# A change to a kernel

A Trainium2 kernel in raw Bass. Each change is traced through the code before it is run; then its result is given, and at the end why.

## The inputs

The reference program's inputs, by name, type and shape:

~~~text
L0_attn_x: float32 [8, 256, 128]
L0_attn_Wqkv: float32 [128, 384]
L0_attn_bqkv: float32 [384]
L0_attn_Wout: float32 [128, 128]
L0_attn_bout: float32 [128]
L0_attn_omega: float32 [2, 16, 8, 32]
L0_attn_quad_nodes: float32 [2]
L0_attn_quad_weights: float32 [2]
L0_ffn_wqkv: float32 [2, 128, 1536]
L0_ffn_q_scale: float32 [2, 64]
L0_ffn_k_scale: float32 [2, 64]
L0_ffn_wo: float32 [2, 512, 128]
L0_ffn_ln_g: float32 [2, 128]
L0_ffn_ln_b: float32 [2, 128]
L0_ffn_w1: float32 [2, 128, 682]
L0_ffn_b1: float32 [2, 682]
L0_ffn_w2: float32 [2, 341, 128]
L0_ffn_b2: float32 [2, 128]
~~~

## The kernel

This version passes the check below. Parts that the changes do not touch are left out, as marked.

~~~python
from contextlib import ExitStack
import concourse.bass as bass
import numpy as np
from concourse import mybir
P = 128
F32 = mybir.dt.float32
BF16 = mybir.dt.bfloat16
ALU = mybir.AluOpType
ACT = mybir.ActivationFunctionType
AXX = mybir.AxisListType.X
BATCH, SEQ, CH = 8, 256, 128
TILES = BATCH * SEQ // P
UPS = SEQ // P
DEPTH = 2
A_HEADS, A_DIM, A_M, A_R = 16, 8, 32, 2
A_FEAT = A_R * A_M
PAIRS = A_HEADS // 2
GROUPS = 2
GH = A_HEADS // GROUPS
GROWS = GH * A_DIM + GH
CLIP = 20.0
HEADS, DIM, WIN = 8, 64, 64
INNER = HEADS * DIM
HP = HEADS // 2
QK_SCALE = -8.0
KEYS = 2 * WIN
VCOL = DIM + 1
MASKED = 1e30
HID = CH * 4 * 2 // 3
HCH = -(-HID // P)
HLAST = HID - (HCH - 1) * P
EPS = 1e-5
def shape_constants():
    half = np.arange(0, DIM, 2, dtype=np.float32)
    inv_freq = (np.float32(1.0) / np.float32(10000.0) ** (half / np.float32(DIM))).astype(np.float32)
    t = np.arange(SEQ, dtype=np.float32)
    freqs = t[:, None] * inv_freq[None, :]
    base = ((half + np.float32(0.4 * DIM)) / np.float32(1.4 * DIM)).astype(np.float32)
    power = (t - SEQ // 2) / np.float32(WIN // 2)
    scale = base[None, :] ** power[:, None]
    cos, sin = np.cos(freqs), np.sin(freqs)
    cos, sin = np.concatenate([cos, cos], 1), np.concatenate([-sin, sin], 1)
# ... lines 43 to 45 left out
    rot = rot.reshape(2, UPS, P, 2, DIM).transpose(0, 2, 1, 3, 4).astype(np.float32)
    q = np.arange(WIN)[:, None] + WIN
    k = np.arange(KEYS)[None, :]
    seen = (k <= q) & (q <= k + WIN)
    mask = np.where(seen, 0.0, MASKED)
    first = np.where(seen & (k >= WIN), 0.0, MASKED)
    masks = np.stack([np.concatenate([first, mask]), np.concatenate([mask, mask])], 1)
    s = np.arange(P)
    causal = (s[:, None] <= s[None, :]).astype(np.float32)
    owner = (s[:, None] // A_DIM == np.arange(A_HEADS)[None, :]).astype(np.float32)
    node = ((s[:, None] // A_M) % A_R == np.arange(A_R)[None, :]).astype(np.float32)
# ... lines 57 to 61 left out
def build(nc, x, Wqkv, bqkv, Wout, bout, omega, nodes, weights, wqkv, q_scale, k_scale, wo, ln_g, ln_b,
          w1, b1, w2, b2, c_rot_cos, c_rot_sin, c_masks, c_ident, c_causal, c_owner, c_node, out):
    with ExitStack() as ctx:
        def sb(name, shape, dt=F32):
            return ctx.enter_context(nc.sbuf_tensor(name, shape, dt))
        def sem(name):
            return ctx.enter_context(nc.semaphore(name))
        x1 = sb("x1", [P, TILES, CH])
        xc = sb("xc", [P, TILES, CH])
        ident = sb("ident", [P, P])
# ... lines 72 to 83 left out
        omega_rows = sb("omega_rows", [P, A_R, A_M])
        omega_pad = sb("omega_pad", [P, A_HEADS, A_FEAT])
        quad = sb("quad", [P, 2, A_R])
        quad_t = sb("quad_t", [P, 8, A_R])
# ... lines 88 to 93 left out
        x_rstd = sb("x_rstd", [P, TILES])
        st6 = sb("st6", [P, 2, UPS, 6])
        st2 = sb("st2", [P, 2, UPS, 2])
        rstd = sb("rstd", [P, 2, UPS])
        a_ss = sb("a_ss", [P, UPS * 2 * A_HEADS])
        a_rn = sb("a_rn", [P, UPS * 2 * A_HEADS])
        xn = sb("xn", [P, UPS, CH])
        xnT = sb("xnT", [P, SEQ])
        a_qkv = sb("a_qkv", [P, UPS, 3 * CH])
        a_sq = sb("a_sq", [P, UPS, 2 * CH])
        a_qkn = sb("a_qkn", [P, UPS, 2 * CH])
        a_qkT = sb("a_qkT", [P, 2, SEQ])
        a_exp = sb("a_exp", [P, 2, 2, SEQ])
        a_qf = sb("a_qf", [P, 2, SEQ])
        a_kz = sb("a_kz", [P, 2, 2, SEQ])
        a_S = sb("a_S", [P, 2, SEQ + P])
        a_vz = sb("a_vz", [P, UPS, GROUPS, GH * (GROWS + A_DIM)])
        a_oT = sb("a_oT", [GROWS, GROUPS, SEQ])
        a_den = sb("a_den", [P, 2, UPS * GROUPS * GH])
        a_o = sb("a_o", [P, UPS, CH])
        a_oT2 = sb("a_oT2", [P, SEQ])
        a_y = sb("a_y", [P, UPS, CH])
        b_wqkv = sb("b_wqkv", [P, 3 * INNER])
        b_wo = sb("b_wo", [P, HP, CH])
        qk_scale = sb("qk_scale", [P, 2, DIM])
        t_cos = sb("t_cos", [P, UPS, 2, DIM])
        t_sin = sb("t_sin", [P, UPS, 2, DIM])
        hT = sb("hT", [P, WIN + SEQ + 1])
        b_x = sb("b_x", [P, CH])
        b_sq = sb("b_sq", [P, 2 * INNER])
        b_ss = sb("b_ss", [P, 2 * HEADS])
        b_rn = sb("b_rn", [P, 2 * HEADS])
        b_qk_rot = sb("b_qk_rot", [P, 2 * INNER])
        b_ra = sb("b_ra", [P, 2 * INNER])
# ... lines 128 to 155 left out
        wide = [ctx.enter_context(nc.psum_tensor(f"wide{i}", [P, 1024], F32)) for i in range(3)]
        bank = [ctx.enter_context(nc.psum_tensor(f"bank{i}", [P, 512], F32)) for i in range(2)]
# ... lines 158 to 162 left out
        zeroed = sem("zeroed")
# ... lines 164 to 179 left out
        den_ready = sem("den_ready")
# ... lines 181 to 187 left out
        vz_ready = sem("vz_ready")
        aqkn_ready = sem("aqkn_ready")
        aqkT_ps = sem("aqkT_ps")
        aqkT_sb = sem("aqkT_sb")
# ... lines 192 to 194 left out
        aS_ps = sem("aS_ps")
        aS_diag = sem("aS_diag")
        aS_off = sem("aS_off")
        av_done = sem("av_done")
        aoT_sb = sem("aoT_sb")
        ao_ps = sem("ao_ps")
        ao_ready = sem("ao_ready")
# ... lines 202 to 252 left out
        CONST_LOADS = 15
        ATTN_LOADS = 4
        FFN_LOADS = 13
        TABLE_OPS = 3 * UPS
        STEPS_B = TILES
        STEPS_C = BATCH
        block = ctx.enter_context(nc.Block())
        def xt(buf, b, u=0, n=1):
            return buf[:, bass.ds(b * UPS + u, n), :]
        def flat(t):
            return t.rearrange("p a c -> p (a c)")
        def one(buf, b, u):
            return flat(xt(buf, b, u))
        @block.sync
        def _(sp):
            xv = x.rearrange("b (u p) c -> p (b u) c", p=P)
            for part in range(4):
                lo = part * TILES // 4
                sp.dma_start(x1[:, lo:lo + TILES // 4, :], xv[:, lo:lo + TILES // 4, :]).then_inc(x_loaded, 16)
            for dst, src in ((ident, c_ident), (causal, c_causal), (owner, c_owner), (node_sel, c_node),
                             (rot_cos, c_rot_cos), (rot_sin, c_rot_sin), (masks_f, c_masks),
                             (a_wqkv, Wqkv), (a_wout, Wout)):
                sp.dma_start(dst[:], src).then_inc(const_loaded, 16)
            sp.dma_start(a_bqkv[:], bqkv.partition_broadcast(P)).then_inc(const_loaded, 16)
            sp.dma_start(a_bout[:], bout.partition_broadcast(P)).then_inc(const_loaded, 16)
            for r in range(A_R):
                sp.dma_start(omega_rows[:, r, :], omega[r].rearrange("h d m -> (h d) m")).then_inc(const_loaded, 16)
            sp.dma_start(quad[:, 0, :], nodes.partition_broadcast(P)).then_inc(const_loaded, 16)
            sp.dma_start(quad[:, 1, :], weights.partition_broadcast(P)).then_inc(const_loaded, 16)
            for l in range(DEPTH):
                if l:
                    sp.wait_ge(wo_ps, l * STEPS_B)
                    sp.wait_ge(tables_ready, l * TABLE_OPS)
                sp.dma_start(b_wqkv[:], wqkv[l]).then_inc(attn_w_loaded, 16)
                sp.dma_start(b_wo[:], wo[l].rearrange("(k p) n -> p k n", p=P)).then_inc(attn_w_loaded, 16)
                sp.dma_start(qk_scale[:, 0, :], q_scale[l].partition_broadcast(P)).then_inc(attn_w_loaded, 16)
                sp.dma_start(qk_scale[:, 1, :], k_scale[l].partition_broadcast(P)).then_inc(attn_w_loaded, 16)
                if l:
                    sp.wait_ge(xc_ready, (l + 1) * STEPS_C)
                    sp.wait_ge(fhnT_sb, l * STEPS_C)
                    sp.wait_ge(gelu_sb, l * STEPS_C)
                    sp.wait_ge(xb_ready, l * STEPS_C)
                else:
                    sp.wait_ge(zeroed, 7)
                for g in range(2):
                    sp.dma_start(c_w1[:, g, 0:HID], w1[l][:, g * HID:(g + 1) * HID]).then_inc(ffn_w_loaded, 16)
                    for c in range(HCH):
                        n = P if c < HCH - 1 else HLAST
                        at = g * HID + c * P
                        sp.dma_start(c_b1[0:n, g, c:c + 1], b1[l][at:at + n].unsqueeze(1)).then_inc(ffn_w_loaded, 16)
                sp.dma_start(c_w2[:, 0:HCH - 1, :],
                             w2[l][0:(HCH - 1) * P].rearrange("(k p) n -> p k n", p=P)).then_inc(ffn_w_loaded, 16)
                sp.dma_start(c_w2[0:HLAST, HCH - 1, :], w2[l][(HCH - 1) * P:HID]).then_inc(ffn_w_loaded, 16)
                sp.dma_start(c_b2[:], b2[l].partition_broadcast(P)).then_inc(ffn_w_loaded, 16)
                sp.dma_start(c_lg[:], ln_g[l].unsqueeze(1)).then_inc(ffn_w_loaded, 16)
                sp.dma_start(c_lb[:], ln_b[l].unsqueeze(1)).then_inc(ffn_w_loaded, 16)
            ov = out.rearrange("b (u p) c -> p (b u) c", p=P)
            for part in range(4):
                lo = part * TILES // 4
                sp.wait_ge(f_ready, part + 1)
                sp.dma_start(ov[:, lo:lo + TILES // 4, :], f_y[:, lo:lo + TILES // 4, :]).then_inc(out_stored, 16)
            sp.wait_ge(out_stored, 4 * 16)
        ZEROED = 7
        SET = UPS * GROUPS + 5
        @block.gpsimd
        def _(pool):
            G = nc.gpsimd
            for buf in (c_w1, c_w2, c_b1, a_kz, a_vz, hT, b_kz):
                G.memset(buf[:], 0.0).then_inc(zeroed, 1)
            pool.wait_ge(zeroed, ZEROED)
            for u in range(UPS):
                for g in range(GROUPS):
                    first = GH * A_DIM
                    G.memset(a_vz[:, u, g, first:first + (GH - 1) * (GROWS + 1) + 1:GROWS + 1],
                             1.0).then_inc(zeroed, 1)
            G.memset(b_v[:], 1.0).then_inc(zeroed, 1)
            G.memset(power[:, 0:1], -0.5).then_inc(zeroed, 1)
            G.memset(power[:, 1:2], 0.5).then_inc(zeroed, 1)
            G.memset(power[:, 2:3], EPS).then_inc(zeroed, 1)
            G.memset(power[:, 3:4], 0.0).then_inc(zeroed, 1)
            pool.wait_ge(zeroed, ZEROED + SET)
            def inverse_root(out, x):
                shape = list(out.shape)
                G.tensor_tensor(x, x, power[:, 2:3].broadcast_to(shape), ALU.add)
                pool.drain()
                return G.tensor_tensor(out, x, power[:, 0:1].broadcast_to(shape), ALU.pow)
            def copied(out, x, b):
                if isinstance(b, int):
                    return G.tensor_tensor(out, x, power[:, 3:4].unsqueeze(2).broadcast_to(list(out.shape)), ALU.add)
                return G.tensor_copy(out, x)
            def inverse_norm(out, x):
                G.tensor_tensor(out, x, power[:, 0:1].broadcast_to(list(out.shape)), ALU.pow)
                pool.drain()
                return G.tensor_scalar(out, out, 1e12, None, ALU.min)
            pool.wait_ge(root_in, 1)
            G.tensor_tensor(quad_t[:, 4], quad_t[:, 3], power[:, 1:2].broadcast_to([P, A_R]),
                            ALU.pow).then_inc(root_ready, 1)
            def a_rstds(i, g):
                pool.wait_ge(a_var[i], g + 1)
                inverse_root(rstd[:, i], st2[:, i, :, 1]).then_inc(a_rstd[i], 1)
            def a_head_norms(g):
                pool.wait_ge(a_ss_ready, g + 1)
                inverse_norm(a_rn[:], a_ss[:]).then_inc(a_rn_ready, 1)
            def a_step(g, front, back, back2):
                if back2:
                    a_rstds(1, g - 2)
                if front:
                    a_head_norms(g + 1)
                if back:
                    a_rstds(0, g - 1)
            for i, tiles in enumerate((slice(0, UPS), slice(UPS, TILES))):
# ... lines 364 to 374 left out
            with pool.Fori(0, DEPTH) as l:
# ... lines 376 to 378 left out
                for u in range(UPS):
                    G.tensor_tensor(t_cos[:, u], rot_cos[:, u], qk_scale[:], ALU.mult).then_inc(tables_ready, 1)
                    for half in range(2):
                        here = slice(half * DIM // 2, (half + 1) * DIM // 2)
                        there = slice((1 - half) * DIM // 2, (2 - half) * DIM // 2)
                        G.tensor_tensor(t_sin[:, u, :, here], rot_sin[:, u, :, here],
                                        qk_scale[:, :, there], ALU.mult).then_inc(tables_ready, 1)
                def taken(m, b, u):
                    pool.wait_ge(hT_ps, m)
                    copied(b_x[:].unsqueeze(1), xt(xc, b, u), b).then_inc(bx_ready, 1)
                def head_norms(m):
                    pool.wait_ge(b_ss_ready, m + 1)
                    inverse_norm(b_rn[:], b_ss[:]).then_inc(b_rn_ready, 1)
# ... lines 392 to 401 left out
                def stream_out(b):
                    copied(c_x[:], xt(xc, b, 0, UPS), b).then_inc(cx_ready, 1)
                    pool.drain()
                    G.tensor_tensor(xt(xc, b, 0, UPS), c_x[:], c_b2[:].unsqueeze(1).broadcast_to([P, UPS, CH]),
                                    ALU.add).then_inc(xb_ready, 1)
                def rstds(m):
                    pool.wait_ge(c_var, m + 1)
                    inverse_root(c_rstd[:], c_st2[:, :, 1]).then_inc(c_rstd_ready, 1)
                def c_read(m):
                    pool.wait_ge(fT_ps, m)
                    pool.wait_ge(xb_ready, m)
# ... lines 413 to 432 left out
        def _(act):
            def copy(dst, src):
                return nc.scalar.activation(dst, src, ACT.Copy)
            def same(dst, src):
                return nc.scalar.activation(dst, src, ACT.Identity)
# ... lines 438 to 441 left out
            def a_front1(g):
                act.wait_ge(xnT_ps, g + 1)
                copy(xnT[:], bank[0][:, 0:SEQ]).then_inc(xnT_sb, 1)
            def a_front2(g):
                act.wait_ge(aqkv_sb, (g + 1) * UPS)
                nc.scalar.activation(a_sq[:], a_qkv[:, :, 0:2 * CH], ACT.Square).then_inc(asq_sb, 1)
            def a_front3(g):
                act.wait_ge(aqkT_ps, g + 1)
                copy(a_qkT[:], bank[0][:].rearrange("p (a t) -> p a t", a=2)).then_inc(aqkT_sb, 1)
            def a_pair_exp(g, p):
                act.wait_ge(feat_ps, g * PAIRS + p + 1)
                at = p % 2 * 512
                nc.scalar.activation(a_exp[:, p % 2], wide[0][:, at:at + 512].rearrange("p (a t) -> p a t", a=2),
                                     ACT.Exp, bias=feat_bias[:, 0:1]).then_inc(feat_exp, 1)
            def a_pair_off(g, p):
                act.wait_ge(aS_ps, g * PAIRS + p + 1)
                copy(a_S[:, :, SEQ:SEQ + P],
                     wide[1][:, 512:512 + SEQ].rearrange("p (h t) -> p h t", t=P)).then_inc(aS_off, 1)
            def a_values(g):
                for u in range(UPS):
                    copy(a_vz[:, u].rearrange("p g (h c) -> p g h c", c=GROWS + A_DIM)[:, :, :, 0:A_DIM],
                         a_qkv[:, u, 2 * CH:3 * CH].rearrange("p (g h d) -> p g h d", g=GROUPS, d=A_DIM)
                         ).then_inc(vz_ready, 1)
            def a_step(g, front, pairs, back):
                for k in range(PAIRS):
                    if pairs:
                        a_pair_exp(g, k)
                    if k == 3 and front:
                        a_front2(g + 1)
                    if k == 0 and back or k > 0 and pairs:
                        a_pair_off(g, k - 1)
                    if k == 0 and front:
                        a_front1(g + 1)
                    if k == 1 and back:
                        act.wait_ge(av_done, g)
                        if pairs:
                            a_values(g)
                        copy(a_oT[:],
                             wide[2][0:GROWS].rearrange("p (g c) -> p g c", c=512)[:, :, 0:SEQ]).then_inc(aoT_sb, 1)
                    if k == 5 and back:
                        act.wait_ge(ao2_ps, g)
                        copy(a_oT2[:], bank[1][:, 0:SEQ]).then_inc(ao2_sb, 1)
                if front:
                    a_front3(g + 1)
            a_front1(0)
            a_front2(0)
            a_front3(0)
            act.wait_ge(zeroed, ZEROED + SET)
            act.wait_ge(prep_done, 1)
            a_values(0)
            a_step(0, True, True, False)
            with act.Fori(1, BATCH - 1) as g:
                a_step(g, True, True, True)
            a_step(BATCH - 1, False, True, True)
            a_step(BATCH, False, False, True)
            with act.Fori(0, DEPTH) as l:
                def b_shifted(m, u):
                    act.wait_ge(hT_ps, m + 1)
                    at = WIN + u * P
                    copy(hT[0:64, at:at + P], bank[0][0:64, 0:P]).then_inc(hT_sb, 1)
                    copy(hT[64:P, at + 1:at + 1 + P], bank[0][64:P, 0:P]).then_inc(hT_sb, 1)
                def b_squares(m):
                    for a in range(2):
                        here = slice(a * INNER, (a + 1) * INNER)
                        act.wait_ge(qk_ps, m * 2 + 1 + a)
                        nc.scalar.activation(b_sq[:, here], wide[1][:, here], ACT.Square).then_inc(sq_sb, 1)
                def b_values(m, u):
                    act.wait_ge(v_ps, m + 1)
                    copy(b_v[:, u, :, :, 0:DIM],
                         wide[2][:].rearrange("p (w h d) -> p w h d", w=2, h=HEADS)).then_inc(v_sb, 1)
                def b_queries_keys(m, u):
                    act.wait_ge(qkT_ps, m + 1)
                    each = wide[2][:].rearrange("p (a k t) -> p a k t", a=2, t=P)
                    copy(b_qT[:], each[:, 0]).then_inc(qT_sb, 1)
                    at = WIN + u * P
                    for hh in range(2):
                        rows = slice(64 * hh, 64 * hh + 64)
                        copy(b_kz[rows, :, hh, at:at + P], each[rows, 1]).then_inc(kz_sb, 1)
                def b_exp(m, half):
                    if half == 0:
                        act.wait_ge(mx_ready, m + 1)
                    for h in range(half * HEADS // 2, (half + 1) * HEADS // 2):
                        last = nc.scalar.activation(b_p[:, h], wide[0][:, h * KEYS:(h + 1) * KEYS], ACT.Exp,
                                                    bias=b_mx[:, h:h + 1], scale=-1.0)
                    last.then_inc(p_exp, 1)
                def b_step(m, u, ahead1, ahead2):
# ... lines 528 to 540 left out
                    act.wait_ge(oT_ps, m + 1)
                    copy(b_oT[:], bank[0][:].rearrange("p (k t) -> p k t", t=P)).then_inc(oT_sb, 1)
                m0 = l * STEPS_B
                b_shifted(m0, 0)
# ... lines 545 to 554 left out
                def c_shifted(m):
                    act.wait_ge(fT_ps, m + 1)
                    same(hT[0:64, WIN:WIN + SEQ], wide[2][0:64, 512:512 + SEQ]).then_inc(fT_sb, 1)
                    same(hT[64:P, WIN + 1:WIN + 1 + SEQ], wide[2][64:P, 512:512 + SEQ]).then_inc(fT_sb, 1)
                def c_gelus(m, first):
                    act.wait_ge(w1_gate_ps, m + 1)
                    if not first:
                        act.wait_ge(act_ready, m * HCH)
                    for c in range(HCH):
                        last = nc.scalar.activation(c_gelu[:, c], wide[1][:, c * SEQ:(c + 1) * SEQ], ACT.Gelu,
                                                    bias=c_b1[:, 1, c:c + 1])
                    last.then_inc(gelu_sb, 1)
                def c_affine(m):
                    act.wait_ge(fhnT_ps, m + 1)
                    nc.scalar.activation(c_hT[:], bank[0][:, 0:SEQ], ACT.Identity, bias=c_lb[:],
                                         scale=c_lg[:]).then_inc(fhnT_sb, 1)
                def c_step(m, ahead, first=False):
                    if ahead >= 3:
                        c_shifted(m + 3)
                    if ahead >= 1:
                        c_gelus(m + 1, first)
                    if ahead >= 2:
                        c_affine(m + 2)
# ... lines 578 to 588 left out
        def _(dve):
            V = nc.vector
            def mult(out, a, b):
                return V.tensor_tensor(out, a, b, ALU.mult)
            def stats(tiles, st6, st2, own=True):
                if own:
                    dve.drain()
                for i, t in enumerate(tiles):
                    V.bn_stats(st6[:, i], t)
                dve.drain()
                for i in range(len(tiles)):
                    last = V.bn_aggr(st2[:, i], st6[:, i])
                return last
            def normalised(out, t, i, st2, rstd):
                return V.tensor_scalar(out, t, st2[:, i, 0:1], rstd[:, i:i + 1], ALU.subtract, ALU.mult)
            def then(ins):
                ins.then_inc(prep_dve, 1)
                prep_count[0] += 1
                dve.wait_ge(prep_dve, prep_count[0])
            prep_count = [0]
            dve.wait_ge(const_loaded, CONST_LOADS * 16)
            V.tensor_scalar(quad_t[:, 0], quad[:, 1], 1.0 / A_M, 2.0 ** -63, ALU.mult, ALU.max).then_inc(quad_logs_in, 1)
            V.tensor_copy(masks[:], masks_f[:].unsqueeze(2).broadcast_to([P, 2, 4, KEYS])).then_inc(masks_ready, 1)
            V.tensor_copy(ident_bf[:], ident[:]).then_inc(masks_ready, 1)
            then(V.tensor_scalar(quad_t[:, 2], quad[:, 1], 0.0, None, ALU.is_gt))
            V.tensor_scalar(quad_t[:, 3], quad[:, 0], 0.0, 2.0, ALU.max, ALU.mult).then_inc(root_in, 1)
            dve.wait_ge(root_ready, 1)
            then(mult(omega_rows[:], omega_rows[:], quad_t[:, 4].unsqueeze(2).broadcast_to([P, A_R, A_M])))
# ... lines 617 to 625 left out
            then(V.tensor_scalar(quad_t[:, 7, 0:1], feat_bias[:, 1:2], -CLIP, None, ALU.add))
            V.tensor_scalar(quad_t[:, 7, 1:2], feat_bias[:, 1:2], CLIP, None, ALU.add).then_inc(feat_bias_ready, 1)
            then(mult(feat_sel[:, 0], quad_t[:, 2], node_sel[:]))
            then(V.tensor_reduce(out=feat_sel[:, 1, 0:1], in_=feat_sel[:, 0], axis=AXX, op=ALU.add))
            dve.wait_ge(feat_ends_exp, 1)
            then(mult(feat_ends[:], feat_ends[:], feat_sel[:, 1, 0:1].broadcast_to([P, 2])))
            V.tensor_copy(quad_t[:, 5], quad_t[:, 4]).then_inc(prep_done, 1)
            def a_front1(g):
                for u in range(UPS):
                    at = bass.ds(g * UPS + u, 1)
                    V.tensor_scalar(xn[:, u], one(x1, g, u), x_st2[:, at, 0], x_rstd[:, at],
                                    ALU.subtract, ALU.mult).then_inc(xn_ready, 1)
            def a_front2(g):
                dve.wait_ge(aqkv_ps, g + 1)
                for u in range(UPS):
                    V.tensor_tensor(a_qkv[:, u], bank[u][:, 0:3 * CH], a_bqkv[:], ALU.add).then_inc(aqkv_sb, 1)
            def a_front3(g):
                dve.wait_ge(asq_sb, g + 1)
                V.tensor_reduce(out=a_ss[:], in_=a_sq[:].rearrange("p u (h d) -> p (u h) d", d=A_DIM),
                                axis=AXX, op=ALU.add).then_inc(a_ss_ready, 1)
            def a_front3b(g):
                dve.wait_ge(a_rn_ready, g + 1)
                dve.wait_ge(aqkv_sb, (g + 1) * UPS)
                for u in range(UPS):
                    r = a_rn[:, u * 2 * A_HEADS:(u + 1) * 2 * A_HEADS].unsqueeze(2)
                    mult(a_qkn[:, u].rearrange("p (h d) -> p h d", d=A_DIM),
                         a_qkv[:, u, 0:2 * CH].rearrange("p (h d) -> p h d", d=A_DIM),
                         r.broadcast_to([P, 2 * A_HEADS, A_DIM])).then_inc(aqkn_ready, 1)
            def a_pair_clip(g, p):
                dve.wait_ge(feat_exp, g * PAIRS + p + 1)
                V.tensor_scalar(a_qf[:, p % 2], a_exp[:, p % 2, 0], feat_ends[:, 0:1], feat_ends[:, 1:2],
                                ALU.max, ALU.min).then_inc(feat_clip, 1)
                for hh in range(2):
                    rows = slice(64 * hh, 64 * hh + 64)
                    V.tensor_scalar(a_kz[rows, p % 2, hh], a_exp[rows, p % 2, 1], feat_ends[rows, 0:1],
                                    feat_ends[rows, 1:2], ALU.max, ALU.min).then_inc(feat_clip, 1)
            def a_pair_diag(g, p):
                dve.wait_ge(aS_ps, g * PAIRS + p + 1)
                mult(a_S[:, :, 0:SEQ].rearrange("p h (a t) -> p h a t", t=P),
                     wide[1][:, 0:512].rearrange("p (h a t) -> p h a t", h=2, t=P),
                     causal[:].unsqueeze(1).unsqueeze(1).broadcast_to([P, 2, 2, P])).then_inc(aS_diag, 1)
            def a_outputs(g):
                dve.wait_ge(ao_ps, g + 1)
                o_v = bank[1][:, 0:UPS * GROUPS * GROWS].rearrange("p (a c) -> p a c", c=GROWS)
                V.tensor_scalar(a_den[:, 0].rearrange("p (a h) -> p a h", h=GH), o_v[:, :, GH * A_DIM:GROWS],
                                1e-6, None, ALU.max).then_inc(den_ready, 1)
                dve.wait_ge(den_ready, g * 2 + 1)
                V.reciprocal(a_den[:, 1], a_den[:, 0]).then_inc(den_ready, 1)
                dve.wait_ge(den_ready, g * 2 + 2)
                mult(a_o[:].rearrange("p u (g h d) -> p (u g) h d", g=GROUPS, d=A_DIM),
                     o_v[:, :, 0:GH * A_DIM].rearrange("p a (h d) -> p a h d", d=A_DIM),
                     a_den[:, 1].rearrange("p (a h) -> p a h", h=GH).unsqueeze(3)
                     .broadcast_to([P, UPS * GROUPS, GH, A_DIM])).then_inc(ao_ready, 1)
            def a_projected(g):
                dve.wait_ge(ay_ps, g + 1)
                V.tensor_tensor(a_y[:], bank[1][:, 0:SEQ].rearrange("p (u c) -> p u c", u=UPS),
                                a_bout[:].unsqueeze(1).broadcast_to([P, UPS, CH]), ALU.add)
                stats([a_y[:, u] for u in range(UPS)], st6[:, 0], st2[:, 0]).then_inc(a_var[0], 1)
            def a_residual(g):
                dve.wait_ge(a_rstd[0], g + 1)
                for u in range(UPS):
                    normalised(a_y[:, u], a_y[:, u], u, st2[:, 0], rstd[:, 0])
                dve.drain()
                V.tensor_tensor(xt(x1, g, 0, UPS), xt(x1, g, 0, UPS), a_y[:], ALU.add)
                stats([one(x1, g, u) for u in range(UPS)], st6[:, 1], st2[:, 1]).then_inc(a_var[1], 1)
            def a_input2(g):
                dve.wait_ge(a_rstd[1], g + 1)
                for u in range(UPS):
                    ins = normalised(one(xc, g, u), one(x1, g, u), u, st2[:, 1], rstd[:, 1])
                ins.then_inc(xc_ready, 1)
            def a_step(g, front, pairs, back, back2):
                for k in range(PAIRS):
                    if pairs:
                        a_pair_clip(g, k)
                    if k == PAIRS - 1 and front:
                        a_front3b(g + 1)
                    if k == 0 and back or k > 0 and pairs:
                        a_pair_diag(g, k - 1)
                    if k == 0 and front:
                        a_front1(g + 1)
                    if k == 0 and back2:
                        a_residual(g - 2)
                    if k == 2 and front:
                        a_front2(g + 1)
                    if k == 2 and back2:
                        a_input2(g - 2)
                    if k == 3 and front:
                        a_front3(g + 1)
                    if k == 3 and back:
                        a_outputs(g - 1)
                    if k == 6 and back:
                        a_projected(g - 1)
# ... lines 718 to 734 left out
            with dve.Fori(0, DEPTH) as l:
                each = "p (a h d) -> p a h d"
                halves = "p (a h b d) -> p a h b d"
                def b_cosine(m, u):
                    for a in range(2):
                        dve.wait_ge(sq_sb, m * 2 + 1 + a)
                        here = slice(a * INNER, (a + 1) * INNER)
                        mult(b_ra[:, here].rearrange("p (h d) -> p h d", d=DIM),
                             wide[1][:, here].rearrange("p (h d) -> p h d", d=DIM),
                             t_cos[:, u, a].unsqueeze(1).broadcast_to([P, HEADS, DIM])).then_inc(rot_a, 1)
                def b_sine(m, u):
                    src = wide[1][:].rearrange(halves, a=2, h=HEADS, b=2)
                    dst = b_rb[:].rearrange(halves, a=2, h=HEADS, b=2)
                    for half in range(2):
                        sin = t_sin[:, u, :, half * DIM // 2:(half + 1) * DIM // 2]
                        mult(dst[:, :, :, half, :], src[:, :, :, 1 - half, :],
                             sin.unsqueeze(2).broadcast_to([P, 2, HEADS, DIM // 2])).then_inc(rot_a, 1)
                def b_squared_norms(m):
                    V.tensor_reduce(out=b_ss[:], in_=b_sq[:].rearrange("p (h d) -> p h d", d=DIM),
                                    axis=AXX, op=ALU.add).then_inc(b_ss_ready, 1)
                def b_rotated(m):
                    dve.wait_ge(rot_a, m * 4 + 4)
                    V.tensor_tensor(b_ra[:], b_ra[:], b_rb[:], ALU.add).then_inc(rot_sum, 1)
                def b_normalised(m):
                    dve.wait_ge(rot_sum, m + 1)
                    dve.wait_ge(b_rn_ready, m + 1)
                    mult(b_qk_rot[:].rearrange("p (h d) -> p h d", d=DIM), b_ra[:].rearrange("p (h d) -> p h d", d=DIM),
                         b_rn[:].unsqueeze(2).broadcast_to([P, 2 * HEADS, DIM])).then_inc(rot_ready, 1)
                def b_maximum(m):
                    dve.wait_ge(s_ps, m + 1)
                    V.tensor_reduce(out=b_mx[:], in_=wide[0][:].rearrange("p (h j) -> p h j", j=KEYS),
                                    axis=AXX, op=ALU.min).then_inc(mx_ready, 1)
                def b_weighted(m):
                    dve.wait_ge(o_ps, m + 1)
                    o_v = wide[2][:].rearrange("p (g c) -> p g c", c=512)[:, :, 0:4 * VCOL]
                    o_v = o_v.rearrange("p g (h d) -> p g h d", d=VCOL)
                    rs = b_rs[:].rearrange("p (g h) -> p g h", g=2).unsqueeze(3)
                    V.reciprocal(rs, o_v[:, :, :, DIM:VCOL]).then_inc(rs_ready, 1)
                    dve.wait_ge(rs_ready, m + 1)
                    mult(b_o[:].rearrange("p (g h) d -> p g h d", g=2), o_v[:, :, :, 0:DIM],
                         rs.broadcast_to([P, 2, HEADS // 2, DIM])).then_inc(o_ready, 1)
                def b_step(m, b, u, ahead1, ahead2):
                    dve.wait_ge(pT_ps, m + 1)
# ... lines 778 to 812 left out
                def c_stats(m):
                    dve.wait_ge(fh_ps, m + 1)
                    stats(tiles, c_st6, c_st2, own=False).then_inc(c_var, 1)
                def c_normalised(m):
                    dve.wait_ge(c_rstd_ready, m + 1)
                    for u in range(UPS):
                        normalised(c_hn[:, u], tiles[u], u, c_st2, c_rstd).then_inc(fhn_ready, 1)
                def c_gated(m):
                    dve.wait_ge(w1_ps, m + 1)
                    dve.wait_ge(gelu_sb, m + 1)
                    for c in range(HCH):
                        V.scalar_tensor_tensor(out=c_act[:, c], in0=wide[0][:, c * SEQ:(c + 1) * SEQ],
                                               scalar=c_b1[:, 0, c:c + 1], in1=c_gelu[:, c],
                                               op0=ALU.add, op1=ALU.mult).then_inc(act_ready, 1)
                def c_added(m, b):
                    dve.wait_ge(xb_ready, m + 1)
                    V.tensor_tensor(xt(xc, b, 0, UPS), xt(xc, b, 0, UPS),
                                    wide[2][:, 0:SEQ].rearrange("p (u c) -> p u c", u=UPS),
                                    ALU.add).then_inc(xc_ready, 1)
                def c_step(m, b, ahead, first=False):
                    if ahead >= 2:
                        c_normalised(m + 2)
                    if ahead >= 3:
                        c_stats(m + 3)
                    if not first:
                        dve.wait_ge(w2_ps, m + 1)
                    if ahead >= 1:
                        c_gated(m + 1)
                    if not first:
                        c_added(m, b)
# ... lines 843 to 855 left out
                def tile(buf, i):
                    return flat(buf[:, bass.ds(f * part + i, 1), :])
# ... lines 858 to 865 left out
        def _(pe):
            T = nc.tensor
            def a_front1(g):
                pe.wait_ge(xn_ready, (g + 1) * UPS)
                for u in range(UPS):
                    last = T.transpose(bank[0][:, u * P:(u + 1) * P], xn[:, u], ident[:])
                last.then_inc(xnT_ps, 1)
            def a_front2(g):
                pe.wait_ge(xnT_sb, g + 1)
                for u in range(UPS):
                    last = T.matmul(bank[u][:, 0:3 * CH], xnT[:, u * P:(u + 1) * P], a_wqkv[:], start=True, stop=True)
                last.then_inc(aqkv_ps, 1)
            def a_front3(g):
                pe.wait_ge(aqkn_ready, (g + 1) * UPS)
                for a in range(2):
                    for u in range(UPS):
                        last = T.transpose(bank[0][:, a * SEQ + u * P:a * SEQ + (u + 1) * P],
                                           a_qkn[:, u, a * CH:(a + 1) * CH], ident[:])
                last.then_inc(aqkT_ps, 1)
            def a_pair_feat(g, p):
                half = p % 2 * 512
                T.matmul(wide[0][:, half:half + 512], omega_pad[:, 2 * p:2 * p + 2, :].rearrange("p a f -> p (a f)"),
                         a_qkT[:].rearrange("p a t -> p (a t)"), start=True, stop=True).then_inc(feat_ps, 1)
            def a_pair_scores(g, p):
                pe.wait_ge(feat_clip, g * (3 * PAIRS) + 3 * p + 3)
                for hh in range(2):
                    for keys, queries, at in ((1, 1, hh * SEQ), (0, 0, hh * SEQ + P), (0, 1, 512 + hh * P)):
                        last = T.matmul(wide[1][:, at:at + P], a_kz[:, p % 2, hh, keys * P:(keys + 1) * P],
                                        a_qf[:, p % 2, queries * P:(queries + 1) * P], start=True, stop=True)
                last.then_inc(aS_ps, 1)
            def a_pair_values(g, p):
                pe.wait_ge(aS_diag, g * PAIRS + p + 1)
                pe.wait_ge(aS_off, g * PAIRS + p + 1)
                for hh in range(2):
                    grp, h = divmod(2 * p + hh, GH)
                    cols = slice(h * GROWS, (h + 1) * GROWS)
                    at = grp * 512
                    T.matmul(wide[2][0:GROWS, at:at + SEQ], a_vz[:, 0, grp, cols], a_S[:, hh, P:P + SEQ],
                             start=h == 0, stop=False)
                    last = T.matmul(wide[2][0:GROWS, at + P:at + SEQ], a_vz[:, 1, grp, cols], a_S[:, hh, 0:P],
                                    start=False, stop=h == GH - 1)
                if p == PAIRS - 1:
                    last.then_inc(av_done, 1)
            def a_turned_back(g):
                for u in range(UPS):
                    for grp in range(GROUPS):
                        at = (u * GROUPS + grp) * GROWS
                        last = T.transpose(bank[1][:, at:at + GROWS], a_oT[:, grp, u * P:(u + 1) * P],
                                           ident[0:GROWS, 0:GROWS])
                last.then_inc(ao_ps, 1)
            def a_step(g, front, pairs, back):
                for k in range(PAIRS):
                    if k == 0:
                        if back:
                            a_pair_values(g - 1, PAIRS - 2)
                        if pairs:
                            pe.wait_ge(aqkT_sb, g + 1)
                    if pairs:
                        a_pair_feat(g, k)
                    if k == 3 and back:
                        if front:
                            pe.wait_ge(aqkv_sb, (g + 2) * UPS)
                        a_turned_back(g - 1)
                    if k == 1 and back:
                        a_pair_values(g - 1, PAIRS - 1)
                    if k >= 2 and pairs:
                        if k == 2:
                            pe.wait_ge(vz_ready, (g + 1) * UPS)
                            if back:
                                pe.wait_ge(aoT_sb, g)
                        a_pair_values(g, k - 2)
                    if k == 0 and back:
                        a_pair_scores(g - 1, PAIRS - 1)
                    if k >= 1 and pairs:
                        a_pair_scores(g, k - 1)
                    if k == 0 and front:
                        a_front1(g + 1)
                    if k == 1 and front:
                        a_front2(g + 1)
                    if k == 2 and back and not pairs:
                        pe.wait_ge(aoT_sb, g)
                    if k == 4 and back:
                        pe.wait_ge(ao_ready, g)
                        for u in range(UPS):
                            last = T.transpose(bank[1][:, u * P:(u + 1) * P], a_o[:, u], ident[:])
                        last.then_inc(ao2_ps, 1)
                    if k == 5 and back:
                        pe.wait_ge(ao2_sb, g)
                        for u in range(UPS):
                            last = T.matmul(bank[1][:, u * CH:(u + 1) * CH], a_oT2[:, u * P:(u + 1) * P], a_wout[:],
                                            start=True, stop=True)
                        last.then_inc(ay_ps, 1)
                    if k == PAIRS - 1 and front:
                        a_front3(g + 1)
            pe.wait_ge(const_loaded, CONST_LOADS * 16)
            a_front1(0)
# ... lines 962 to 970 left out
            with pe.Fori(0, DEPTH) as l:
                def b_stream(m):
                    pe.wait_ge(bx_ready, m + 1)
                    T.transpose(bank[0][:, 0:P], b_x[:], ident[:]).then_inc(hT_ps, 1)
                def b_qk(m, u):
                    pe.wait_ge(hT_sb, m * 2 + 2)
                    at = WIN + u * P
                    for a in range(2):
                        T.matmul(wide[1][:, a * INNER:(a + 1) * INNER], hT[:, at:at + P],
                                 b_wqkv[:, a * INNER:(a + 1) * INNER], start=True, stop=True).then_inc(qk_ps, 1)
                def b_values(u):
                    for w in range(2):
                        at = u * P + w * WIN
                        last = T.matmul(wide[2][:, w * INNER:(w + 1) * INNER], hT[:, at:at + KEYS],
                                        b_wqkv[:, 2 * INNER:3 * INNER], start=True, stop=True)
                    last.then_inc(v_ps, 1)
                def b_turn(m):
                    pe.wait_ge(v_sb, m + 1)
                    pe.wait_ge(rot_ready, m + 1)
                    for c in range(2 * HP):
                        last = T.transpose(wide[2][:, c * P:(c + 1) * P], b_qk_rot[:, c * P:(c + 1) * P], ident[:])
                    last.then_inc(qkT_ps, 1)
                def b_scores(u):
                    kind = 0 if u == 0 else 1
                    for half in range(2):
                        T.matmul(wide[0][:, half * 512:half * 512 + 512], ident_bf[:],
                                 masks[:, kind].rearrange("p h j -> p (h j)"), start=True, stop=False)
                        for k in range(half * HP // 2, (half + 1) * HP // 2):
                            for w in range(2):
                                at = u * P + w * WIN
                                last = T.matmul(wide[0][w * WIN:(w + 1) * WIN, k * 2 * KEYS:(k + 1) * 2 * KEYS],
                                                b_qT[:, k, w * WIN:(w + 1) * WIN], b_kz[:, k, :, at:at + KEYS],
                                                start=False, stop=k % 2 == 1)
                    last.then_inc(s_ps, 1)
                def b_queries_keys_out(m):
                    pe.wait_ge(qT_sb, m + 1)
                    pe.wait_ge(kz_sb, m * 2 + 2)
# ... lines 1008 to 1061 left out
                def c_stream(m):
                    pe.wait_ge(cx_ready, m + 1)
                    for u in range(UPS):
                        last = T.transpose(wide[2][:, 512 + u * P:512 + (u + 1) * P], c_x[:, u], ident[:])
                    last.then_inc(fT_ps, 1)
                def c_back(m):
                    pe.wait_ge(fT_sb, m * 2 + 2)
                    for u in range(UPS):
                        at = WIN + u * P
                        last = T.transpose(bank[1][:, u * P:(u + 1) * P], hT[:, at:at + P], ident[:])
                    last.then_inc(fh_ps, 1)
                def c_normed(m):
                    pe.wait_ge(fhn_ready, (m + 1) * UPS)
                    for u in range(UPS):
                        last = T.transpose(bank[0][:, u * P:(u + 1) * P], c_hn[:, u], ident[:])
                    last.then_inc(fhnT_ps, 1)
                def c_hidden(m, g):
                    for c in range(HCH):
                        last = T.matmul(wide[g][:, c * SEQ:(c + 1) * SEQ], c_w1[:, g, c * P:(c + 1) * P],
                                        c_hT[:], start=True, stop=True)
                    last.then_inc(w1_gate_ps if g else w1_ps, 1)
                def c_step(m, ahead, first=False):
                    if ahead >= 1:
                        pe.wait_ge(fhnT_sb, m + 2)
# ... lines 1086 to 1121 left out
_INS = ['L0_attn_x', 'L0_attn_Wqkv', 'L0_attn_bqkv', 'L0_attn_Wout', 'L0_attn_bout', 'L0_attn_omega',
        'L0_attn_quad_nodes', 'L0_attn_quad_weights', 'L0_ffn_wqkv', 'L0_ffn_q_scale', 'L0_ffn_k_scale',
        'L0_ffn_wo', 'L0_ffn_ln_g', 'L0_ffn_ln_b', 'L0_ffn_w1', 'L0_ffn_b1', 'L0_ffn_w2', 'L0_ffn_b2']
def kernel(**inputs):
# ... lines 1126 to 1130 left out
    for name, a in [(n, inputs[n]) for n in _INS] + list(constants.items()):
        a = np.ascontiguousarray(a)
        arrays[name] = a
        args.append(nc.dram_tensor(name, a.shape, mybir.dt.from_np(a.dtype), kind="ExternalInput").ap())
    result = nc.dram_tensor("result", (BATCH, SEQ, CH), F32, kind="ExternalOutput").ap()
# ... lines 1136 to 1139 left out
~~~

## The check

Each version is built for the chip and then run in the instruction-level simulator with its race detector on. The run must end, and the outputs must be finite and agree with the reference within bounds. A version can fail by a data race, a semaphore race, a deadlock, NaN or inf, wrong values, a read of memory that it has not written, or a refusal by the build. The simulator fills memory that was never written with NaN and refuses most reads of bytes that still belong to an earlier tile.

## Change 1, to the kernel above

~~~diff
--- before.py
+++ after.py
@@ -15,9 +15,9 @@
 A_HEADS, A_DIM, A_M, A_R = 16, 8, 32, 2
 A_FEAT = A_R * A_M
 PAIRS = A_HEADS // 2
-GROUPS = 2
-GH = A_HEADS // GROUPS
-GROWS = GH * A_DIM + GH
+QUAD = 32
+GH = P // QUAD
+GROUPS = A_HEADS // GH
 CLIP = 20.0
 HEADS, DIM, WIN = 8, 64, 64
 INNER = HEADS * DIM
@@ -106,10 +106,10 @@
         a_exp = sb("a_exp", [P, 2, 2, SEQ])
         a_qf = sb("a_qf", [P, 2, SEQ])
         a_kz = sb("a_kz", [P, 2, 2, SEQ])
-        a_S = sb("a_S", [P, 2, SEQ + P])
-        a_vz = sb("a_vz", [P, UPS, GROUPS, GH * (GROWS + A_DIM)])
-        a_oT = sb("a_oT", [GROWS, GROUPS, SEQ])
-        a_den = sb("a_den", [P, 2, UPS * GROUPS * GH])
+        a_S = sb("a_S", [P, 4, 2, SEQ + P])
+        a_vz = sb("a_vz", [P, UPS, A_HEADS, QUAD])
+        a_oT = sb("a_oT", [P, GROUPS, SEQ])
+        a_den = sb("a_den", [P, 2, UPS, A_HEADS])
         a_o = sb("a_o", [P, UPS, CH])
         a_oT2 = sb("a_oT2", [P, SEQ])
         a_y = sb("a_y", [P, UPS, CH])
@@ -313,18 +313,14 @@
                 sp.dma_start(ov[:, lo:lo + TILES // 4, :], f_y[:, lo:lo + TILES // 4, :]).then_inc(out_stored, 16)
             sp.wait_ge(out_stored, 4 * 16)
         ZEROED = 7
-        SET = UPS * GROUPS + 5
+        SET = 6
         @block.gpsimd
         def _(pool):
             G = nc.gpsimd
             for buf in (c_w1, c_w2, c_b1, a_kz, a_vz, hT, b_kz):
                 G.memset(buf[:], 0.0).then_inc(zeroed, 1)
             pool.wait_ge(zeroed, ZEROED)
-            for u in range(UPS):
-                for g in range(GROUPS):
-                    first = GH * A_DIM
-                    G.memset(a_vz[:, u, g, first:first + (GH - 1) * (GROWS + 1) + 1:GROWS + 1],
-                             1.0).then_inc(zeroed, 1)
+            G.memset(a_vz[:, :, :, A_DIM:A_DIM + 1], 1.0).then_inc(zeroed, 1)
             G.memset(b_v[:], 1.0).then_inc(zeroed, 1)
             G.memset(power[:, 0:1], -0.5).then_inc(zeroed, 1)
             G.memset(power[:, 1:2], 0.5).then_inc(zeroed, 1)
@@ -455,13 +451,12 @@
                                      ACT.Exp, bias=feat_bias[:, 0:1]).then_inc(feat_exp, 1)
             def a_pair_off(g, p):
                 act.wait_ge(aS_ps, g * PAIRS + p + 1)
-                copy(a_S[:, :, SEQ:SEQ + P],
+                copy(a_S[:, p % 4, :, SEQ:SEQ + P],
                      wide[1][:, 512:512 + SEQ].rearrange("p (h t) -> p h t", t=P)).then_inc(aS_off, 1)
             def a_values(g):
                 for u in range(UPS):
-                    copy(a_vz[:, u].rearrange("p g (h c) -> p g h c", c=GROWS + A_DIM)[:, :, :, 0:A_DIM],
-                         a_qkv[:, u, 2 * CH:3 * CH].rearrange("p (g h d) -> p g h d", g=GROUPS, d=A_DIM)
-                         ).then_inc(vz_ready, 1)
+                    copy(a_vz[:, u, :, 0:A_DIM],
+                         a_qkv[:, u, 2 * CH:3 * CH].rearrange("p (h d) -> p h d", d=A_DIM)).then_inc(vz_ready, 1)
             def a_step(g, front, pairs, back):
                 for k in range(PAIRS):
                     if pairs:
@@ -476,8 +471,7 @@
                         act.wait_ge(av_done, g)
                         if pairs:
                             a_values(g)
-                        copy(a_oT[:],
-                             wide[2][0:GROWS].rearrange("p (g c) -> p g c", c=512)[:, :, 0:SEQ]).then_inc(aoT_sb, 1)
+                        copy(a_oT[:], wide[2][:].rearrange("p (g t) -> p g t", t=SEQ)).then_inc(aoT_sb, 1)
                     if k == 5 and back:
                         act.wait_ge(ao2_ps, g)
                         copy(a_oT2[:], bank[1][:, 0:SEQ]).then_inc(ao2_sb, 1)
@@ -661,21 +655,22 @@
                                     feat_ends[rows, 1:2], ALU.max, ALU.min).then_inc(feat_clip, 1)
             def a_pair_diag(g, p):
                 dve.wait_ge(aS_ps, g * PAIRS + p + 1)
-                mult(a_S[:, :, 0:SEQ].rearrange("p h (a t) -> p h a t", t=P),
+                mult(a_S[:, p % 4, :, 0:SEQ].rearrange("p h (a t) -> p h a t", t=P),
                      wide[1][:, 0:512].rearrange("p (h a t) -> p h a t", h=2, t=P),
                      causal[:].unsqueeze(1).unsqueeze(1).broadcast_to([P, 2, 2, P])).then_inc(aS_diag, 1)
             def a_outputs(g):
                 dve.wait_ge(ao_ps, g + 1)
-                o_v = bank[1][:, 0:UPS * GROUPS * GROWS].rearrange("p (a c) -> p a c", c=GROWS)
-                V.tensor_scalar(a_den[:, 0].rearrange("p (a h) -> p a h", h=GH), o_v[:, :, GH * A_DIM:GROWS],
-                                1e-6, None, ALU.max).then_inc(den_ready, 1)
-                dve.wait_ge(den_ready, g * 2 + 1)
+                o_v = [bank[u][:].rearrange("p (h c) -> p h c", c=QUAD) for u in range(UPS)]
+                for u in range(UPS):
+                    V.tensor_scalar(a_den[:, 0, u].unsqueeze(2), o_v[u][:, :, A_DIM:A_DIM + 1],
+                                    1e-6, None, ALU.max).then_inc(den_ready, 1)
+                dve.wait_ge(den_ready, g * 3 + 2)
                 V.reciprocal(a_den[:, 1], a_den[:, 0]).then_inc(den_ready, 1)
-                dve.wait_ge(den_ready, g * 2 + 2)
-                mult(a_o[:].rearrange("p u (g h d) -> p (u g) h d", g=GROUPS, d=A_DIM),
-                     o_v[:, :, 0:GH * A_DIM].rearrange("p a (h d) -> p a h d", d=A_DIM),
-                     a_den[:, 1].rearrange("p (a h) -> p a h", h=GH).unsqueeze(3)
-                     .broadcast_to([P, UPS * GROUPS, GH, A_DIM])).then_inc(ao_ready, 1)
+                dve.wait_ge(den_ready, g * 3 + 3)
+                for u in range(UPS):
+                    ins = mult(a_o[:, u].rearrange("p (h d) -> p h d", d=A_DIM), o_v[u][:, :, 0:A_DIM],
+                               a_den[:, 1, u].unsqueeze(2).broadcast_to([P, A_HEADS, A_DIM]))
+                ins.then_inc(ao_ready, 1)
             def a_projected(g):
                 dve.wait_ge(ay_ps, g + 1)
                 V.tensor_tensor(a_y[:], bank[1][:, 0:SEQ].rearrange("p (u c) -> p u c", u=UPS),
@@ -888,52 +883,51 @@
                          a_qkT[:].rearrange("p a t -> p (a t)"), start=True, stop=True).then_inc(feat_ps, 1)
             def a_pair_scores(g, p):
                 pe.wait_ge(feat_clip, g * (3 * PAIRS) + 3 * p + 3)
+                if not (p == 0 and isinstance(g, int) and g == 0):
+                    pe.wait_ge(aS_diag, g * PAIRS + p)
+                    pe.wait_ge(aS_off, g * PAIRS + p)
                 for hh in range(2):
                     for keys, queries, at in ((1, 1, hh * SEQ), (0, 0, hh * SEQ + P), (0, 1, 512 + hh * P)):
                         last = T.matmul(wide[1][:, at:at + P], a_kz[:, p % 2, hh, keys * P:(keys + 1) * P],
                                         a_qf[:, p % 2, queries * P:(queries + 1) * P], start=True, stop=True)
                 last.then_inc(aS_ps, 1)
-            def a_pair_values(g, p):
-                pe.wait_ge(aS_diag, g * PAIRS + p + 1)
-                pe.wait_ge(aS_off, g * PAIRS + p + 1)
-                for hh in range(2):
-                    grp, h = divmod(2 * p + hh, GH)
-                    cols = slice(h * GROWS, (h + 1) * GROWS)
-                    at = grp * 512
-                    T.matmul(wide[2][0:GROWS, at:at + SEQ], a_vz[:, 0, grp, cols], a_S[:, hh, P:P + SEQ],
-                             start=h == 0, stop=False)
-                    last = T.matmul(wide[2][0:GROWS, at + P:at + SEQ], a_vz[:, 1, grp, cols], a_S[:, hh, 0:P],
-                                    start=False, stop=h == GH - 1)
-                if p == PAIRS - 1:
+            def a_values(g, grp):
+                pe.wait_ge(aS_diag, g * PAIRS + 2 * grp + 2)
+                pe.wait_ge(aS_off, g * PAIRS + 2 * grp + 2)
+                for keys in range(UPS):
+                    for j in range(GH):
+                        p, hh = 2 * grp + j // 2, j % 2
+                        weights = a_S[:, p % 4, hh, P:P + SEQ] if keys == 0 else a_S[:, p % 4, hh, 0:P]
+                        last = T.matmul(wide[2][j * QUAD:(j + 1) * QUAD, grp * SEQ + keys * P:(grp + 1) * SEQ],
+                                        a_vz[:, keys, grp * GH + j], weights,
+                                        start=keys == 0, stop=keys == UPS - 1)
+                if grp == GROUPS - 1:
                     last.then_inc(av_done, 1)
             def a_turned_back(g):
+                pe.wait_ge(aoT_sb, g + 1)
                 for u in range(UPS):
                     for grp in range(GROUPS):
-                        at = (u * GROUPS + grp) * GROWS
-                        last = T.transpose(bank[1][:, at:at + GROWS], a_oT[:, grp, u * P:(u + 1) * P],
-                                           ident[0:GROWS, 0:GROWS])
+                        last = T.transpose(bank[u][:, grp * P:(grp + 1) * P], a_oT[:, grp, u * P:(u + 1) * P],
+                                           ident[:])
                 last.then_inc(ao_ps, 1)
             def a_step(g, front, pairs, back):
                 for k in range(PAIRS):
-                    if k == 0:
-                        if back:
-                            a_pair_values(g - 1, PAIRS - 2)
-                        if pairs:
-                            pe.wait_ge(aqkT_sb, g + 1)
+                    if k == 0 and pairs:
+                        pe.wait_ge(aqkT_sb, g + 1)
                     if pairs:
                         a_pair_feat(g, k)
+                    if k == 1 and back:
+                        a_values(g - 1, GROUPS - 1)
+                    if k >= 3 and k % 2 and pairs:
+                        if k == 3:
+                            pe.wait_ge(vz_ready, (g + 1) * UPS)
+                            if back:
+                                pe.wait_ge(aoT_sb, g)
+                        a_values(g, k // 2 - 1)
                     if k == 3 and back:
                         if front:
                             pe.wait_ge(aqkv_sb, (g + 2) * UPS)
                         a_turned_back(g - 1)
-                    if k == 1 and back:
-                        a_pair_values(g - 1, PAIRS - 1)
-                    if k >= 2 and pairs:
-                        if k == 2:
-                            pe.wait_ge(vz_ready, (g + 1) * UPS)
-                            if back:
-                                pe.wait_ge(aoT_sb, g)
-                        a_pair_values(g, k - 2)
                     if k == 0 and back:
                         a_pair_scores(g - 1, PAIRS - 1)
                     if k >= 1 and pairs:
@@ -942,8 +936,6 @@
                         a_front1(g + 1)
                     if k == 1 and front:
                         a_front2(g + 1)
-                    if k == 2 and back and not pairs:
-                        pe.wait_ge(aoT_sb, g)
                     if k == 4 and back:
                         pe.wait_ge(ao_ready, g)
                         for u in range(UPS):
~~~

### Trace

1. Hunks in order.
 - Constants: QUAD=32, GH=4, GROUPS=4; GROWS is gone.
 - Buffers: a_S gains a slot dimension of 4; a_vz becomes [P,2,16,32]; a_oT becomes [P,4,256]; a_den becomes [P,2,2,16].
 - Pool: SET=6, and one strided memset of ones in a_vz.
 - ACT: `a_pair_off` writes slot p%4, `a_values` uses the new layout, and the a_oT copy takes all of wide[2].
 - DVE: `a_pair_diag` writes slot p%4; `a_outputs` reads both bank[0] and bank[1], with three den_ready increments per g.
 - PE: explicit aS_diag/aS_off waits in `a_pair_scores`; per-group `a_values` into 32-partition strips of wide[2]; `a_turned_back` fills both banks and waits aoT_sb; the schedule in `a_step` moves; the `k == 2 and back and not pairs` wait is removed.

2. Space per partition: a_S goes 3072 to 12288, a_vz 10240 to 4096, a_oT 2048 to 4096, and a_den stays 256. The net is +5120 bytes. The full total cannot be formed from the printed declarations, and the growth is small.

3. Does `SET = 6` match? One a_vz memset, one b_v memset and four power memsets make 6, so zeroed ends at 13 and `pool.wait_ge(zeroed, ZEROED + SET)` can be met. The ones memset follows `pool.wait_ge(zeroed, ZEROED)`, so it cannot be overtaken by the zero fill. It writes column 8 of each head; columns 9..31 stay zero. ACT waits 13 before `a_values(0)`, and PE takes vz_ready from ACT, so every byte of a_vz is written before PE reads it.

4. Head indexing in PE `a_values`. For grp=1, j=3: p=3, hh=1, slot 3, head 7, and a_vz index 1*4+3=7. They agree. For keys=0 the weights are columns 128..383 of a_S, that is (keys 0, queries 0) then (keys 0, queries 1), 256 wide. For keys=1 they are columns 0..127, (keys 1, queries 1), into output columns grp*256+128 onward. The score layout `(1, 1, hh * SEQ), (0, 0, hh * SEQ + P), (0, 1, 512 + hh * P)` matches.

5. Do the start flags clear a live partial sum? Groups 0 and 1 share wide[2]'s first bank, 2 and 3 its second. For grp 0, keys=0 starts at quadrants 0, 1, 2, 3 in turn. The Trainium skill's PSUM page says a start clears the bits of the whole bank, but only on the quadrants written, and that groups in different quadrants of one bank are independent. So j=1's start leaves j=0 alone, and keys=1 adds onto columns 128..255. Group 1's start then clears group 0's bits, not its data, after group 0 has finished. No partial sum is lost.

6. Operand legality: K=128, M=32, N=256 or 128, output partitions starting at 0, 32, 64 and 96. The Trainium skill's TensorE page allows column tiles at exactly those starts. Each output stays in one bank (grp 1 covers columns 256..511, grp 2 covers 512..767). Different column tiles may write one bank, and all share one row tile. ACT's a_oT read covers all 128 partitions and 1024 columns, all of which the four groups write.

7. Slot reuse in a_S. PE issues scores(g,p) at k=p+1 and values for groups 0, 1, 2 at k=3, 5, 7, with group 3 at k=1 of the next step. Can diag or off overwrite a slot still being read?
 - Pair 4 (slot 0) needs group 0's read at k=3; its scores come at k=5.
 - Pair 6 (slot 2) needs group 1 at k=5; its scores come at k=7.
 - Pair 7 (slot 3) comes at the next k=0.
 - The next g's pair 0 needs group 2 at k=7; its scores come at k=1. Pair 2 needs group 3 at k=1; its scores come at k=3.

 Matmuls complete in program order, and both writers wait `aS_ps`, so every overwrite follows the read. Reads wait aS_diag and aS_off at 8g+2grp+2, the second pair of the group.

8. wide[1] reuse: the old protection sat in `a_pair_values`. Now scores(g,p) waits aS_diag and aS_off at 8g+p, exactly all earlier pairs. For g=0, p=0 both are skipped, with no earlier pair. For scores(0,7) the value is 7; for scores(1,0) it is 8. DVE reads the first bank and ACT the second, so they do not collide.

9. Does a cycle arise? Middle step g.
 - PE k=0: feat(g,0), then scores(g-1,7), which needs clip(g-1,7) and diag/off(g-1,6), all from the previous step.
 - DVE k=0: clip(g,0), then diag(g-1,7). ACT k=0: exp(g,0), then off(g-1,7).
 - PE k=1: values(g-1,3) needs those two; it raises av_done to g. Then scores(g,0) needs clip(g,0). ACT k=1 needs scores(g,0), then av_done, then gives vz_ready and aoT_sb.
 - PE k=3: feat(g,3), then values(g,0) needs vz_ready and aoT_sb=g, and also aS_diag and aS_off=8g+2, which DVE and ACT give at k=2 after scores(g,1). turned_back needs aqkv_sb from DVE k=2.
 - DVE k=3: diag(g,2) waits for scores(g,2), which PE issues after turned_back and which needs only clip(g,2) and pair 1. Then a_outputs gets ao_ps, before PE k=4 waits ao_ready.

 No edge points back. At g=0 the back parts vanish. At g=8 PE does scores(7,7), values(7,3), turned_back(7), and the wait in turned_back replaces the removed one.

10. bank[0] is newly shared by a_turned_back. Who else holds it? xnT is copied before front2 (xnT_sb); the qkv in it is read before aqkv_sb reaches (g+2)*2, awaited before turned_back. At g=7 there is no front, but the last content, qkT(7), was copied before aqkT_sb, awaited at k=0. After turned_back the next writer is front3 at k=7, behind `pe.wait_ge(ao_ready, g)` at k=4. That increment sits on the u=1 multiply only, while bank[0] is read by u=0; the VectorE queue is strict FIFO, so the u=0 read comes first.

 bank[1]: a_projected's read of the previous result precedes clip(g-1,7) on DVE, which scores(g-1,7) at k=0 awaits. That holds for g=7 and g=8 too.

11. a_outputs arithmetic. Transposing a_oT[:, grp] puts head 4grp+j at columns grp*128+32j, that is head*32+c, matching `"p (h c) -> p h c", c=QUAD`. Column 8 is the denominator, 0..7 the values. den_ready gains 2+1 per g; for g=0 the waits are 2 and 3, for g=7 they are 23 and 24. The reciprocal covers both u. Each multiply has one PSUM and one SBUF input, within the skill's limit.

12. Write-after-read elsewhere: ACT rewrites a_vz and a_oT only after av_done=g, which follows PE's reads of both in program order. feat's halves of wide[0] remain protected by the feat_clip wait two pairs earlier.

13. Left-out declarations and prep lines could name GROWS or hold a constraint; nothing printed does. No fault was found. The riskiest new access is turned_back's use of bank[0], closed by the aqkv_sb wait before it and the ao_ready wait after it; the 32-partition starts come next, closed by step 5. The forecast is a pass.

Verdict before the run: it passes the check (chance of passing: 87 in 100).

### Result

The version passed the check.

## Why change 1 passed

A near version failed with a data race:

~~~text
PsumBankConflict: PSUM bank conflict (core 0): DVE READ(wide1) and the earlier PE WRITE(wide1) both use PSUM bank 2, partitions 0-31, and nothing orders them: the earlier instruction is PE instruction #26 and engine DVE is only synchronized with PE instructions through #18.
Prior Instruction I-1728 :  PE Matmult out=[dt.float32@wide1_set+384:[[1024, 128], [1, 128]]] in=[dt.float32@a_qf_set+256:[[512, 128], [1, 128]], dt.float32@a_kz_set+768:[[1024, 128], [1, 128]]] start_tensor_calc=True stop_tensor_calc=True tile_size=(128, 128) tile_position=(0, 0) 
[cut]
~~~

From that version to this one:

~~~diff
--- before.py
+++ after.py
@@ -884,4 +884,7 @@
             def a_pair_scores(g, p):
                 pe.wait_ge(feat_clip, g * (3 * PAIRS) + 3 * p + 3)
+                if not (p == 0 and isinstance(g, int) and g == 0):
+                    pe.wait_ge(aS_diag, g * PAIRS + p)
+                    pe.wait_ge(aS_off, g * PAIRS + p)
                 for hh in range(2):
                     for keys, queries, at in ((1, 1, hh * SEQ), (0, 0, hh * SEQ + P), (0, 1, 512 + hh * P)):
@@ -902,4 +905,5 @@
                     last.then_inc(av_done, 1)
             def a_turned_back(g):
+                pe.wait_ge(aoT_sb, g + 1)
                 for u in range(UPS):
                     for grp in range(GROUPS):
@@ -913,8 +917,4 @@
                     if pairs:
                         a_pair_feat(g, k)
-                    if k == 3 and back:
-                        if front:
-                            pe.wait_ge(aqkv_sb, (g + 2) * UPS)
-                        a_turned_back(g - 1)
                     if k == 1 and back:
                         a_values(g - 1, GROUPS - 1)
@@ -925,4 +925,8 @@
                                 pe.wait_ge(aoT_sb, g)
                         a_values(g, k // 2 - 1)
+                    if k == 3 and back:
+                        if front:
+                            pe.wait_ge(aqkv_sb, (g + 2) * UPS)
+                        a_turned_back(g - 1)
                     if k == 0 and back:
                         a_pair_scores(g - 1, PAIRS - 1)
@@ -933,6 +937,4 @@
                     if k == 1 and front:
                         a_front2(g + 1)
-                    if k == 2 and back and not pairs:
-                        pe.wait_ge(aoT_sb, g)
                     if k == 4 and back:
                         pe.wait_ge(ao_ready, g)
~~~

The place most easily broken is reuse of `wide[1]`. The passing kernel had no semaphore in `a_pair_scores` for this. The protection sat in `a_pair_values(g, k - 2)`, which waited for that pair's `aS_diag` and `aS_off` before `a_pair_scores(g, k - 1)` was issued. Grouping the value matmuls by four heads moves those waits: group 0 is first read at k=3, after the scores of pair 1 at k=2. `feat_clip` does not replace them, because DVE runs `a_pair_clip(g, 1)` before `a_pair_diag(g, 0)`.

The new lines `pe.wait_ge(aS_diag, g * PAIRS + p)` and `pe.wait_ge(aS_off, g * PAIRS + p)` demand that every earlier pair has been evacuated; only the very first pair skips them.

The near version lacks these two waits; it also lacks the `aoT_sb` wait in `a_turned_back` and issues `a_turned_back` earlier at k=3, but those lines do not touch `wide[1]`. Its PE write at `wide1_set+384` is `hh * SEQ + P` with hh=1, and the operand offsets 256 and 768 belong to an odd pair. The DVE read is likely `a_pair_diag` of the pair before, probably pairs 0 and 1: DVE is synchronized only through PE #18, while the write is #26.

The deciding rule, that two engines must be ordered on one PSUM bank and quadrant, is in the message and on the Trainium skill's PSUM page.

The trace in hindsight. The forecast was right, and step 8 decided it: it names the old protection in `a_pair_values` and shows the new waits cover all earlier pairs, with 7 for scores(0,7) and 8 for scores(1,0). The recounts agree: +5120 bytes, `zeroed` at 13, `den_ready` waits of 23 and 24 at g=7. The pass settles the doubt about a cycle in step 9 and the fit in step 2, whose full total rested on left-out declarations. It also settles step 13's doubt that a left-out line names GROWS. Step 10 leans on VectorE's strict FIFO for the u=0 read; the simulator accepted it, and a chip was not run.

To carry over. When a change delays or regroups the consumer of a PSUM result, list the waits that sat in the moved block and check that each later write to the same bank still waits for the reader, since a wait on an unrelated operand issued earlier on that reader's engine does not cover it.
